# Macaron block: half-step feed-forward layers around causal latent-key attention

A Trainium2 kernel in raw Bass, and a series of changes to it. Each change is traced through the code, then its result is given.

The kernel runs rounds `t` from -2 to `B`. In one round it prepares batch t + 2 (norms, feed-forward, queries, keys), finds score maxima for batch t + 1, attends batch t and closes batch t - 1. PE fills PSUM banks by front units, `max_unit`, scores and `weigh_latents`; ACT and DVE read them back, Pool builds masks and scale factors, and SP (ACT too, for the first keys) stacks queries and keys by DMA. Causality of the score maxima comes from extra rows `KS:KC` of the operands, where `mask_q` and `mask_k` multiply to a large negative score for later keys. Counted semaphores such as `f_full`, `f_free`, `w_pe` and `w_dve` order all engines, with a fixed number of increments per round or per setup step.

## The inputs

The reference program's inputs, by name, type and shape:

~~~text
L0_attn_x_bld: float32 [16, 512, 128]
L0_attn_Wq: float32 [128, 16, 64]
L0_attn_Wkv_down: float32 [128, 32]
L0_attn_Wk_up: float32 [32, 16, 64]
L0_attn_Wv_up: float32 [32, 16, 64]
L0_attn_Wout: float32 [16, 64, 128]
L0_ffn_kernel: float32 [128, 128]
L0_ffn_bias: float32 [128]
L0_ffn_a: float32 [128, 16]
L0_ffn_b: float32 [16, 128]
~~~

## The kernel

This version passes the check below. Parts that the changes do not touch are left out, as marked.

~~~python
from contextlib import ExitStack
import concourse.bass as bass
from concourse import mybir
F32 = mybir.dt.float32
F32R = mybir.dt.float32r
ALU = mybir.AluOpType
ACT = mybir.ActivationFunctionType
AX = mybir.AxisListType
P = 128
B, L, D = 16, 512, 128
H, HD, LD = 16, 64, 32
RANK = 16
TT = L // P
HG = P // LD
G = H // HG
EPS = 1e-5
QMAX = 7.0
ROUND = 1.5 * 2.0 ** 23
KS = 3 * LD
QUINT = 5
MASK_ROWS = -(-P // QUINT)
STEP_BITS = 26
KC = KS + MASK_ROWS
KM = KC + 1
KEY_BLOCKS = 8
MASK_STEPS = 2 * QUINT + 8 + 2 * TT
DIAG_BLOCK = [5, 6, 0, 4]
PLAIN_BLOCK = [1, 2, 3, 7]
F_UNITS = 9
HALF = H // 2
RING = 3
MAX_TILES = HALF * TT
HALF_UNITS = ([unit for h in (0, 4, 2, 6) for unit in (
    [(h, 3)], [(h, 2), (h, 0)], [(h + 1, 3)], [(h + 1, 2), (h + 1, 0)], [(h, 1), (h + 1, 1)])])
PAIR_UNITS = len(HALF_UNITS) // 2
A_DELAY = 4
A_ORDER = ([(0, u) for u in HALF_UNITS] + [(1, u) for u in HALF_UNITS[:A_DELAY]] + [(0, None)]
           + [(1, u) for u in HALF_UNITS[A_DELAY:]] + [(1, None)])
A_UNITS = len(A_ORDER)
MAX_T = [A_ORDER.index((half, None)) for half in range(2)]
LAST_OF_HALF = [max(v for v, (of, u) in enumerate(A_ORDER) if of == half and u) for half in range(2)]
T_UNITS = 3
EARLY_MASKS = 2
STEPS = G * TT
SHARED = [L // (L - P * j) for j in range(TT)]
SHARED = [n - n % 2 if n > 1 else 1 for n in SHARED]
GROUP_SCORES = sum(HG // n for n in SHARED)
SCORES = G * GROUP_SCORES
DMA = 16
Q_DMAS = 3 * HG // 2
def wait_batch(eng, sem, t, off, per, k):
    if isinstance(t, int):
        if t * per + off * per + k > 0:
            eng.wait_ge(sem, t * per + off * per + k)
    else:
        eng.wait_ge(sem, t * per + (off * per + k))
def nth(par):
    return DMA // 2, DMA - DMA // 2 * par
A_AT = [[], [0], [0, 3, 4, 5], [2], [0, 1, 2, 2, 4], [0, 4], [1], [2, 5], [1, 1, 2], [0, 2, 4, 5], [0, 2, 3, 5], [], [0, 2, 2, 3], [3, 5], [0, 0, 2, 5], [0, 0, 0, 3]]
assert sum(len(at) for at in A_AT) == A_UNITS - 1 and len(A_AT) == STEPS
FIRST_A_AT = [[], [0], [0, 3, 4, 5], [2], [0, 1, 2, 2, 4], [0, 4], [1], [2, 5], [1, 1, 2], [0, 2, 4, 5], [0, 2, 3, 5], [], [0, 2, 2, 3], [3, 5], [0, 0, 2, 5], [0, 0, 0, 3]]
assert [sum(len(at) for at in table) for table in (A_AT, FIRST_A_AT)] == [A_UNITS - 1] * 2
assert len(FIRST_A_AT) == STEPS
def units_at(t):
    return FIRST_A_AT if t == -1 else A_AT
def units_of(t, s):
    table = units_at(t)
    first = sum(len(at) for at in table[:s])
    return list(range(first, first + len(table[s])))
def score_unit(s, e):
    g, j = divmod(s, TT)
    return g * GROUP_SCORES + sum(HG // n for n in SHARED[:j]) + e // SHARED[j]
FRONT_AT = [0, 1, 4, 5, 8, 9, 11, 13, 14]
FIRST_FRONT_AT = [0, 1, 4, 5, 8, 9, 11, 13, 14]
MASK_AT = [1, 4, 7, 10]
TAIL_AT = [7, 10, 12]
LAG = 2
WEIGH = [[], [3, 2], [2], [2]]
WEIGH_SLOT = [0, 1, 1, 0]
WEIGH_ONES = [[], [2], [6], []]
PARTS = 2
ADD_AT = [(1, 0, 2, 0), (1, 1, 3, 0), (2, 0, 3, 1), (2, 1, 4, 0)]
NORM_AT = [4, 10]
NORM_TILES = [[0, 1], [2, 3], [], []]
FIRST_TILES = [[0], [1], [2], [3]]
SCALE_AT = [4, 5, 6, 6]
LAST_WEIGH = [[], [3, 2], [], [3, 2]]
LAST_ONES = [[], [2, 5], [], []]
BUSY = [1, 6, 9, 1]
LAST_ADD_AT = [(1, 0, 3), (1, 1, 3), (2, 0, 4), (2, 1, 4)]
WIDE_FROM = GROUP_SCORES
Y_READ = max(lag for r, lags in enumerate(WEIGH) for lag in lags if (r - lag) % TT == TT - 1)
INVERT_AT = [2]
SPREAD_AT = [4, 5]
ADDED = [1, 2]
DEN_PARTS = [3, 0]
def macaron_block(nc, x, wq, wkv_down, wk_up, wv_up, wout, ffn_w, ffn_bias, ffn_a, ffn_b, out):
    ctx = ExitStack()
    with ctx:
        def sb(name, shape, dt=F32):
            return ctx.enter_context(nc.sbuf_tensor(name, shape, dt))
        def sem(name):
            return ctx.enter_context(nc.semaphore(name))
# ... lines 104 to 113 left out
        half_bias = sb("half_bias", [P, D])
        identity = sb("identity", [P, P])
        ones = sb("ones", [P, P])
        neg_half = sb("neg_half", [P, TT])
        group_ones = sb("group_ones", [P, G * TT, LD])
        wq_t = sb("wq_t", [P, H // 2, D])
        wk_t = sb("wk_t", [P, H // 2, LD])
        wv_t = sb("wv_t", [P, H // 2, LD])
        a_t = sb("a_t", [RANK, P])
        w_query = sb("w_query", [P, H // 2, 2, LD])
        w_out = sb("w_out", [P, G, D])
        w_ffn = sb("w_ffn", [P, D])
        absmax = sb("absmax", [P, 4])
        quant = sb("quant", [P, 2, D])
        x_in = sb("x_in", [P, 2, TT, D])
        xb = sb("xb", [P, TT, D])
        x1 = sb("x1", [P, 2, TT, D])
        x1_back = sb("x1_back", [P, TT, D])
        x2 = sb("x2", [P, TT, D])
        x2b = sb("x2b", [P, TT, D])
# ... lines 134 to 138 left out
        f_shift = sb("f_shift", [P, 2, TT])
        first_shift = sb("first_shift", [P, 2, TT])
        t_stats = sb("t_stats", [P, TT, 6])
        t_mv = sb("t_mv", [P, TT, 2])
        t_var = sb("t_var", [P, TT])
        t_rstd = sb("t_rstd", [P, TT])
        t_shift = sb("t_shift", [P, 2, TT])
        xn = sb("xn", [P, TT, D])
        xn_t = sb("xn_t", [P, L])
        xn3 = sb("xn3", [P, TT, D])
        xn3_t = sb("xn3_t", [P, L])
        q_high = sb("q_high", [P, G, L], F32R)
        q_low = sb("q_low", [P, G, L], F32R)
        lat_staged = sb("lat_staged", [P, TT, LD])
        keys_staged = sb("keys_staged", [KS, L], F32R)
        q_stack = [sb(f"q_stack{i}", [KM, H, L], F32R) for i in range(2)]
        keys = [sb(f"keys{i}", [KM, KEY_BLOCKS, P], F32R) for i in range(2)]
        lat = [sb(f"lat{i}", [P, TT, LD]) for i in range(2)]
        maxima = sb("maxima", [P, H * TT])
# ... lines 158 to 164 left out
        banks = [ctx.enter_context(nc.psum_tensor(f"bank{i}", [P, L], F32)) for i in range(8)]
# ... lines 166 to 169 left out
        def score_bank(t, u):
            if t == B - 1 and u >= WIDE_FROM:
                return wide_scores[(u - WIDE_FROM) % len(wide_scores)]
            return (score0, score1)[u % 2]
        def out_tile(t, i):
            if t == B:
                return (*ring, aux)[i][:, 0:D]
            return aux[:, i * D:(i + 1) * D]
# ... lines 178 to 186 left out
        x_loaded = [sem("x_loaded0"), sem("x_loaded1")]
        xb_made = sem("xb_made")
        f_dve = sem("f_dve")
        f_moments = sem("f_moments")
        f_pool = sem("f_pool")
        f_rstd_made = sem("f_rstd_made")
        f_normed = sem("f_normed")
        f_full = sem("f_full")
        f_free = sem("f_free")
        qh_made = sem("qh_made")
        kh_made = sem("kh_made")
        x1_saved = [sem("x1_saved0"), sem("x1_saved1")]
        x1_loaded = sem("x1_loaded")
        q_stacked = [[sem(f"q_stacked{half}{pair}") for pair in range(2)] for half in range(2)]
        keys_landed = sem("keys_landed")
        lat_landed = sem("lat_landed")
        a_full = sem("a_full")
        a_free = sem("a_free")
        max_made = sem("max_made")
# ... lines 206 to 231 left out
        def wait_batch_alone(eng, sem, t, off, per, k):
            wait_batch(eng, sem, t, off, per, k)
            eng.sem_inc(waits_passed, 1)
        def probs_of(s):
            return later_probs[s % TT - 1] if s % TT else first_probs[s // TT % 2]
        def stages(t):
            known = isinstance(t, int)
            return [not known or 0 <= t + off < B for off in (0, 1, 2, -1)]
        def is_first(t):
            return isinstance(t, int) and t == -2
        def front_bank(t, u):
            own = (score0, score1, y_bank, den_bank)
            return own[u - 3] if is_first(t) and 3 <= u < 3 + G else aux
        def rounds(eng, one_round):
            for t in range(-2, B + 1):
                one_round(t, t % 2)
        def stack_head(eng, par, half, e):
            g0 = 2 * half
            for part, src in enumerate((q_high, q_high, q_low)):
                dst = q_stack[par][part * LD:(part + 1) * LD, g0 * HG:(g0 + 2) * HG, :]
                dst = dst.rearrange("c (g e) l -> c g e l", e=HG)[:, :, e, :]
                eng.dma_start(dst.bitcast(F32), src[e * LD:(e + 1) * LD, g0:g0 + 2, :].bitcast(F32)).then_inc(q_stacked[half][e // 2], DMA)
        def place_keys(eng, par):
            staged = keys_staged[:].rearrange("c (b k) -> c b k", k=P).bitcast(F32)
            for to, of in ((slice(1, 5), slice(0, 4)), (slice(5, 7), slice(0, 2)), (slice(0, 8, 7), slice(2, 4))):
                eng.dma_start(keys[par][0:KS, to, :].bitcast(F32), staged[:, of, :]).then_inc(keys_landed, DMA)
        block = ctx.enter_context(nc.Block())
        @block.sync
        def _(sp):
# ... lines 261 to 268 left out
            ):
                sp.dma_start(dst, src).then_inc(late_loaded, DMA)
            def one_round(t, par):
                attend, top, prep, end = stages(t)
                front_at = FIRST_FRONT_AT if t == -1 else FRONT_AT
                def place_max(half):
                    wait_batch_alone(sp, a_free, t, 1 - half, A_UNITS, MAX_T[half] + 1)
                    dst = q_stack[(1 + half + par) % 2][KC:KM, half * HALF:(half + 1) * HALF, :]
                    sp.dma_start(dst.rearrange("o h (i q) -> o (h i) q", q=P).bitcast(F32),
                                 max_t[half][:].bitcast(F32)).then_inc(max_landed[half], DMA)
                if attend:
                    place_max(1)
                if top:
                    wait_batch_alone(sp, f_free, t, 1, F_UNITS, 9)
                    wait_batch_alone(sp, pv_done, t, -1, STEPS, STEPS)
                    sp.dma_start(lat[1 - par][:], lat_staged[:]).then_inc(lat_landed, DMA)
# ... lines 285 to 292 left out
                if prep:
                    wait_batch_alone(sp, f_free, t, 2, F_UNITS, 2)
                    sp.dma_start(out_tiles[t + 2], x1[:, par]).then_inc(x1_saved[par], DMA)
                def stack_queries(half):
                    wait_batch_alone(sp, f_free, t, 2, F_UNITS, 3 + 2 * (half + 1))
                    wait_batch_alone(sp, s_full, t, 0, SCORES, SCORES // 2 * (half + 1))
                    for e in range(HG):
                        stack_head(sp, par, half, e)
# ... lines 301 to 307 left out
                if prep:
                    if not is_first(t):
                        wait_batch_alone(sp, f_free, t, 2, F_UNITS, 8)
                        wait_batch_alone(sp, s_full, t, 0, SCORES, SCORES)
                        place_keys(sp, par)
# ... lines 313 to 318 left out
        def _(pool):
            nc.gpsimd.memset(identity[:], 0.0).then_inc(const_made, 1)
            nc.gpsimd.memset(ones[:], 1.0).then_inc(const_made, 1)
            nc.gpsimd.memset(neg_half[:], -0.5).then_inc(const_made, 1)
            nc.gpsimd.memset(group_ones[:], 0.0).then_inc(const_made, 1)
            pool.wait_ge(const_made, 4)
            nc.gpsimd.affine_select(out=identity[:], in_=identity[:], compare_op=ALU.not_equal, fill=1.0, base=0,
                                    pattern=[[-1, P]], channel_multiplier=1).then_inc(const_made, 1)
            pool.wait_ge(const_made, 5)
            for r in range(QUINT):
                nc.gpsimd.memset(mask_q[:, r::QUINT], 2.0 ** (STEP_BITS * (2 - r))).then_inc(mask_made, 1)
            pool.wait_ge(mask_made, QUINT)
            nc.gpsimd.affine_select(out=mask_q, in_=mask_q, compare_op=ALU.is_ge, fill=0.0, base=0,
                                    pattern=[[1, P]], channel_multiplier=-QUINT).then_inc(mask_made, 1)
            pool.wait_ge(mask_made, QUINT + 1)
            nc.gpsimd.affine_select(out=mask_q, in_=mask_q, compare_op=ALU.is_ge, fill=0.0, base=QUINT - 1,
                                    pattern=[[-1, P]], channel_multiplier=QUINT).then_inc(mask_made, 1)
            pool.wait_ge(mask_made, QUINT + 2)
            def mask_keys():
                base = QUINT + 2
                pool.wait_ge(xb_made, 1)
                for i in range(2):
                    nc.gpsimd.memset(keys[i][KS:KM].bitcast(F32), 1.0).then_inc(mask_made, 1)
                for r in range(QUINT):
                    nc.gpsimd.memset(mask_k[:, r::QUINT], -2.0 ** (STEP_BITS * (r - 2) - 6)).then_inc(mask_made, 1)
                pool.wait_ge(mask_made, base + 2 + QUINT)
                nc.gpsimd.affine_select(out=mask_k, in_=mask_k, compare_op=ALU.is_ge, fill=-2.0 ** 74, base=QUINT - 1,
                                        pattern=[[-1, P]], channel_multiplier=QUINT).then_inc(mask_made, 1)
                pool.wait_ge(mask_made, base + 3 + QUINT)
            def place_masks():
                base = QUINT + 2
                pool.wait_ge(f_rstd_made, 2)
                for i in range(2):
                    nc.gpsimd.memset(keys[i][KS:KC].bitcast(F32), 0.0).then_inc(mask_made, 1)
                pool.wait_ge(mask_made, base + 5 + QUINT)
                nc.gpsimd.affine_select(out=mask_k, in_=mask_k, compare_op=ALU.is_ge, fill=0.0, base=0,
                                        pattern=[[1, P]], channel_multiplier=-QUINT).then_inc(mask_made, 1)
                pool.wait_ge(mask_made, base + 6 + QUINT)
                for i in range(2):
                    for block in DIAG_BLOCK:
                        nc.gpsimd.tensor_copy(keys[i][KS:KC, block, :], mask_k).then_inc(mask_made, 1)
                pool.wait_ge(mask_made, MASK_STEPS)
            def select_rows():
                for of in range(G * TT):
                    nc.gpsimd.memset(group_ones[:, of, of::G * TT], 1.0).then_inc(ones_made, 1)
                pool.wait_ge(ones_made, G * TT)
            def one_round(t, par):
                attend, top, prep, end = stages(t)
                front_at = FIRST_FRONT_AT if t == -1 else FRONT_AT
                def scale_and_bias(moments, per, off, mv, var, rstd, shift, chain, links, done):
                    wait_batch_alone(pool, moments, t, off, per, per)
                    nc.gpsimd.tensor_scalar(var, mv[:, :, 1], EPS, None, ALU.add).then_inc(chain, 1)
                    nc.gpsimd.tensor_scalar(shift[:, 0], mv[:, :, 0], -1.0, None, ALU.mult).then_inc(chain, 1)
                    wait_batch(pool, chain, t, off, links, links - 1)
                    nc.gpsimd.tensor_tensor(rstd, var, neg_half[:], ALU.pow).then_inc(chain, 1)
                    wait_batch(pool, chain, t, off, links, links)
                    nc.gpsimd.tensor_tensor(shift[:, 1], shift[:, 0], rstd, ALU.mult).then_inc(done, 1)
                def first_rstd(off):
                    wait_batch_alone(pool, f_moments, t, off, 2, 1)
                    nc.gpsimd.tensor_scalar(f_var[:, 0], f_mv[:, 0, :, 1], EPS, None, ALU.add).then_inc(f_pool, 1)
                    nc.gpsimd.tensor_scalar(first_shift[:, 0], f_mv[:, 0, :, 0], -1.0, None, ALU.mult).then_inc(f_pool, 1)
                    wait_batch(pool, f_pool, t, off, 6, 2)
                    nc.gpsimd.tensor_tensor(f_rstd[:, 0], f_var[:, 0], neg_half[:], ALU.pow).then_inc(f_pool, 1)
                    wait_batch(pool, f_pool, t, off, 6, 3)
                    nc.gpsimd.tensor_tensor(first_shift[:, 1], first_shift[:, 0], f_rstd[:, 0], ALU.mult).then_inc(f_rstd_made, 1)
                def close_y(i):
                    tile = slice(i * P, (i + 1) * P)
                    wait_batch(pool, y_free, t, -1, G, G)
                    wait_batch(pool, den_made, t, -1, G, i + 1)
                    nc.gpsimd.tensor_tensor(y_norm[:, :, tile], y_sb[:, :, tile], y_norm[:, :, tile],
                                            ALU.mult).then_inc(y_normed, 1)
                def add_probs(off, g, j, part):
                    turn = PARTS * (g * len(ADDED) + ADDED.index(j)) + part
                    wait_batch(pool, pv_done, t, off, STEPS, g * TT + 1)
                    wait_batch(pool, p_ready, t, off, STEPS, g * TT + j + 1)
                    if j != ADDED[0]:
                        wait_batch(pool, added, t, off, PARTS * G * len(ADDED), turn - PARTS + 1)
                    heads = slice(part * HG // PARTS, (part + 1) * HG // PARTS)
                    total = first_probs[g % 2][:, heads, j * P:L]
                    nc.gpsimd.tensor_tensor(total, total, later_probs[j - 1][:, heads], ALU.add).then_inc(added, 1)
                def adds(s, behind):
                    for j, part, step, at in ADD_AT:
                        if at == behind and (s - step) % TT == 0:
                            if s >= step and attend and t < B - 1:
                                add_probs(0, (s - step) // TT, j, part)
                            if s < step and end and t < B:
                                add_probs(-1, (s - step + STEPS) // TT, j, part)
                def scale_y(g):
                    wait_batch(pool, den_made, t, -1, G, g + 1)
                    if g == 0:
                        wait_batch(pool, y_free, t, -1, G, G)
                    nc.gpsimd.tensor_tensor(y_norm[:, g, :], y_sb[:, g, :], y_norm[:, g, :], ALU.mult).then_inc(y_normed, 1)
                for s in range(STEPS):
                    if is_first(t) and s == 0:
# ... lines 413 to 436 left out
                    if is_first(t) and s == 0:
                        pool.wait_ge(w_dve, 3)
                        pool.wait_ge(bias_loaded, DMA)
                        nc.gpsimd.tensor_scalar(half_bias[:], half_bias[:], 0.5, None, ALU.mult).then_inc(const_made, 1)
                        pool.wait_ge(const_made, 6)
                    if prep and s == 0:
                        wait_batch(pool, f_free, t, 1, F_UNITS, 2)
                        nc.gpsimd.tensor_tensor(xb[:], x_in[:, par], half_bias[:, None, :].broadcast_to([P, TT, D]),
                                                ALU.add).then_inc(xb_made, 1)
# ... lines 446 to 456 left out
        def _(act):
# ... lines 458 to 464 left out
            def mask_queries(i, g):
                heads = q_stack[i][KS:KC, g * HG:(g + 1) * HG, :].rearrange("r h (i q) -> r (h i) q", q=P)
                nc.scalar.activation(heads, mask_q[:, None, :].broadcast_to([MASK_ROWS, HG * TT, P]),
                                     ACT.Copy).then_inc(mask_kept, 1)
            act.wait_ge(mask_made, QUINT + 2)
            for g in range(EARLY_MASKS):
                mask_queries(0, g)
# ... lines 472 to 477 left out
            def one_round(t, par):
# ... lines 479 to 497 left out
                def read_y(off, g):
                    wait_batch(act, pv_done, t, off, STEPS, TT * (g + 1))
                    wait_batch(act, y_normed, t, off - 1, G, g + 1)
                    nc.scalar.activation(y_sb[:, g, :], y_bank[:], ACT.Copy).then_inc(y_free, 1)
                def normalise(s, e):
                    for i in NORM_TILES[e] if prep and s == NORM_AT[0] else []:
# ... lines 504 to 525 left out
                for s in range(STEPS):
                    if t == -1:
                        for g in range(G):
                            if s == MASK_AT[g]:
                                mask_queries(1, g)
                    if end and s - 1 == TAIL_AT[1]:
                        wait_batch(act, t_full, t, -1, T_UNITS, 2)
                        nc.scalar.activation(xn3_t[:], aux[:], ACT.Copy).then_inc(t_free, 1)
                    if prep and s - 1 in front_at:
                        u = front_at.index(s - 1)
                        wait_batch(act, f_full, t, 2, F_UNITS, u + 1)
                        if u in (0, 2):
                            nc.scalar.activation(xn_t[:], front_bank(t, u)[:], ACT.Copy).then_inc(f_free, 1)
                            if is_first(t) and u == 0:
                                for g in range(EARLY_MASKS, G):
                                    mask_queries(0, g)
                        elif 3 <= u < 3 + G:
                            for stacked in q_stacked[(u - 3) // 2]:
                                wait_batch(act, stacked, t, 2, Q_DMAS * DMA, 0)
                            nc.scalar.activation(q_high[:, u - 3, :], front_bank(t, u)[:], ACT.Copy).then_inc(qh_made, 1)
                        elif u == 3 + G:
                            wait_batch(act, keys_landed, t, 2, DMA, 0)
                            nc.scalar.activation(keys_staged[:], front_bank(t, u)[0:KS, :], ACT.Copy).then_inc(kh_made, 1)
                        elif u == 4 + G:
                            wait_batch(act, lat_landed, t, 2, DMA, 0)
                            nc.scalar.activation(lat_staged[:].rearrange("p i c -> p (i c)"), front_bank(t, u)[:, 0:TT * LD],
                                                 ACT.Copy).then_inc(f_free, 1)
                    if attend:
                        exp(s, 0)
# ... lines 555 to 568 left out
                if is_first(t):
                    act.wait_ge(f_free, 8)
                    place_keys(act, par)
            rounds(act, one_round)
        @block.tensor
        def _(pe):
            pe.wait_ge(ffn_loaded, 3 * DMA)
            pe.wait_ge(const_made, 5)
            nc.tensor.transpose(score0[0:RANK, 0:P], a_in[:], identity[:])
            pe.wait_ge(w_dve, 1)
            nc.tensor.transpose(score1[0:1, 0:P], absmax[:, 0:1], identity[:]).then_inc(w_pe, 1)
            pe.wait_ge(w_dve, 2)
            nc.tensor.matmul(score0[:, 0:D], a_t[:], b_in[:], start=True, stop=True)
            nc.tensor.matmul(score1[:, 0:1], ones[0:1, :], absmax[0:1, 2:3], start=True, stop=True).then_inc(w_pe, 1)
            pe.wait_ge(w_loaded, 2 * DMA)
            for j in range(H // 2):
# ... lines 585 to 587 left out
            def query_products():
                pe.wait_ge(w_dve, 4)
                for j in range(H // 2):
                    for odd in range(2):
                        rows = slice(odd * HD, (odd + 1) * HD)
                        last = nc.tensor.matmul(ring[odd][:, j * LD:(j + 1) * LD], wq_t[rows, j, :], wk_t[rows, j, :],
                                                start=True, stop=True)
                last.then_inc(w_pe, 1)
            def value_products():
                for j in range(H // 2):
                    last = nc.tensor.transpose(ring[2][:, j * LD:(j + 1) * LD], wv_in[:, j * P:(j + 1) * P],
                                               identity[0:LD, 0:LD])
                last.then_inc(w_pe, 1)
                pe.wait_ge(w_dve, 6)
                pe.wait_ge(f_free, 3 + G)
                for j in range(H // 2):
                    for odd, o_bank in enumerate((y_bank, den_bank)):
                        rows = slice(odd * HD, (odd + 1) * HD)
                        e, g = (2 * j + odd) % HG, (2 * j + odd) // HG
                        last = nc.tensor.matmul(o_bank[e * LD:(e + 1) * LD, g * D:(g + 1) * D], wv_t[rows, j, :],
                                                wout_in[rows, j, :], start=True, stop=True)
                last.then_inc(w_pe, 1)
            def one_round(t, par):
                attend, top, prep, end = stages(t)
                front_at = FIRST_FRONT_AT if t == -1 else FRONT_AT
                def score(s, e):
# ... lines 614 to 627 left out
                    nc.tensor.matmul(score_bank(t, u)[:, 0:heads * n], keys[par][:, PLAIN_BLOCK[j], :],
                                     q_stack[par][:, first:first + heads, j * P:L], start=True, stop=True).then_inc(s_full, 1)
                def weigh_latents(off, s):
                    g, j = divmod(s, TT)
                    wait_batch(pe, p_ready, t, off, STEPS, s + 1)
                    if s == 0:
                        wait_batch(pe, lat_landed, t, off, DMA, DMA)
                    if j == 0:
                        wait_batch(pe, y_free, t, off, G, g)
                    for e in range(HG):
                        last = nc.tensor.matmul(y_bank[e * LD:(e + 1) * LD, j * P:L], lat[(par + off) % 2][:, j, :],
                                         probs_of(s)[:, e, 0:L - P * j], start=(j == 0), stop=(j == TT - 1))
                    last.then_inc(pv_done, 1)
# ... lines 641 to 659 left out
                def max_unit(v):
# ... lines 661 to 665 left out
                    if unit is None:
                        wait_batch(pe, max_made, t, off, 2, half + 1)
                        nc.tensor.transpose(bank[0:MAX_TILES, 0:P], maxima[:, half * MAX_TILES:(half + 1) * MAX_TILES],
                                            identity[:]).then_inc(a_full, 1)
                        return
                    if unit in (HALF_UNITS[0], HALF_UNITS[PAIR_UNITS]):
                        wait_batch(pe, q_stacked[half][HALF_UNITS.index(unit) // PAIR_UNITS], t, 1, Q_DMAS * DMA, Q_DMAS * DMA)
                    if v == 0:
                        wait_batch(pe, keys_landed, t, 1, 3 * DMA, 3 * DMA)
                        if isinstance(t, int) and t == -1:
                            pe.wait_ge(mask_kept, G)
                            pe.wait_ge(mask_made, 2 * QUINT + 8 + TT)
                        if t == 0:
                            pe.wait_ge(mask_kept, 2 * G)
                    col = 0
                    for h, j in unit:
# ... lines 682 to 690 left out
                        last = nc.tensor.matmul(bank[:, col:col + n], q_stack[1 - par][0:KC, half * HALF + h, j * P:(j + 1) * P],
                                                keys[1 - par][0:KC, blocks, :], start=True, stop=True)
                        col += n
                    last.then_inc(a_full, 1)
                def front_unit(u):
                    bank = front_bank(t, u)
                    if is_first(t) and u == 1:
                        pe.wait_ge(w_dve, 3)
                    if is_first(t) and u == 3 + G:
                        pe.wait_ge(late_loaded, 5 * DMA)
                    if is_first(t) and 3 <= u <= 3 + G:
                        pe.wait_ge(w_dve, 5)
                        pe.wait_ge(f_free, 3)
                    else:
                        wait_batch(pe, f_free, t, 2, F_UNITS, u)
                    turns = sum(s <= front_at[u] for s in TAIL_AT)
                    if end:
                        wait_batch(pe, t_free, t, -1, T_UNITS, turns)
                    if u in (0, 2):
                        wait_batch(pe, f_normed, t, 2, 2, 1 + u // 2)
                        for i in range(TT):
                            last = nc.tensor.transpose(bank[:, i * P:(i + 1) * P], xn[:, i, :], identity[:])
                    elif u == 1:
                        for i in range(TT):
                            last = nc.tensor.matmul(bank[:, i * D:(i + 1) * D], xn_t[:, i * P:(i + 1) * P], w_ffn[:],
                                                    start=True, stop=True)
                    elif u < 7:
                        w = w_query[:, 2 * (u - 3):2 * (u - 2)].rearrange("p j e c -> p (j e c)")
                        last = nc.tensor.matmul(bank[:], w, xn_t[:], start=True, stop=True)
                    elif u == 7:
                        last = nc.tensor.matmul(bank[0:KS, :], wkv3[:].rearrange("p r c -> p (r c)"), xn_t[:],
                                                start=True, stop=True)
                    else:
                        for i in range(TT):
                            last = nc.tensor.matmul(bank[:, i * LD:(i + 1) * LD], xn_t[:, i * P:(i + 1) * P],
                                                    wkv3[:, 0, :], start=True, stop=True)
                    last.then_inc(f_full, 1)
                def tail_waits(u):
                    wait_batch(pe, t_free, t, -1, T_UNITS, u)
                    if prep:
                        turns = sum(s < TAIL_AT[u] for s in front_at)
                        wait_batch(pe, f_free, t, 2, F_UNITS, turns)
                    elif u == 0:
                        pe.wait_ge(f_free, F_UNITS * B)
                def stay_busy(n):
                    pe.wait_ge(exp_done, B * SCORES)
                    for _ in range(n):
                        nc.tensor.matmul(score1[:, 0:L // 2], identity[:], wq_in[:, 0:L // 2], start=True, stop=True)
                def stay_busy_by_columns(n):
                    pe.wait_ge(exp_done, B * SCORES)
                    for i in range(n):
                        for e in range(HG):
                            nc.tensor.matmul(score1[e * LD:(e + 1) * LD, 0:L], identity[:, e * LD:(e + 1) * LD],
                                             wq_in[:, 0:L], start=True, stop=True)
# ... lines 745 to 794 left out
                    def max_units(slot):
                        for v, at in zip(tiles, units_at(t)[s]):
                            if at == slot:
                                max_unit(v)
# ... lines 799 to 833 left out
        def _(dve):
            dve.wait_ge(ffn_loaded, 3 * DMA)
            nc.vector.tensor_reduce(absmax[:, 0:1], ffn_in[:], AX.X, ALU.max, apply_absolute_value=True).then_inc(w_dve, 1)
            chain = [0]
            def link(ins):
                chain[0] += 1
                ins.then_inc(w_chain, 1)
                dve.wait_ge(w_chain, chain[0])
            dve.wait_ge(w_pe, 1)
            link(nc.vector.tensor_reduce(absmax[0:1, 1:2], score1[0:1, 0:P], AX.X, ALU.max))
            nc.vector.tensor_scalar(absmax[0:1, 2:3], absmax[0:1, 1:2], 1.0 / QMAX, None, ALU.mult)
            nc.vector.tensor_copy(a_t[:], score0[0:RANK, 0:P]).then_inc(w_dve, 1)
            dve.wait_ge(x_loaded[0], DMA)
            for i in range(TT):
# ... lines 848 to 859 left out
            link(nc.vector.tensor_tensor(quant[:, 1], score0[:, 0:D], quant[:, 0], ALU.add))
            nc.vector.tensor_scalar(w_ffn[:], quant[:, 1], 0.5, None, ALU.mult).then_inc(w_dve, 1)
            dve.wait_ge(w_pe, 3)
            for i in range(2):
                nc.vector.tensor_copy(wq_t[:, i * 4:(i + 1) * 4, :].rearrange("p j d -> p (j d)"), ring[i][:])
            nc.vector.tensor_copy(wk_t[:].rearrange("p j c -> p (j c)"), ring[2][:, 0:H // 2 * LD]).then_inc(w_dve, 1)
            def keep_queries():
                dve.wait_ge(w_pe, 4)
                for odd in range(2):
                    last = nc.vector.tensor_scalar(w_query[:, :, odd, :],
                                                   ring[odd][:, 0:H // 2 * LD].rearrange("p (j c) -> p j c", c=LD),
                                                   HD ** -0.5, None, ALU.mult)
                last.then_inc(w_dve, 1)
            def keep_values():
                dve.wait_ge(w_pe, 5)
                nc.vector.tensor_copy(wv_t[:].rearrange("p j c -> p (j c)"), ring[2][:, 0:H // 2 * LD]).then_inc(w_dve, 1)
                dve.wait_ge(w_pe, 6)
                for odd, o_bank in enumerate((y_bank, den_bank)):
                    for e in (odd, odd + 2):
                        rows = slice(e * LD, (e + 1) * LD)
                        last = nc.vector.tensor_copy(w_out[rows].rearrange("p g o -> p (g o)"), o_bank[rows, :])
                last.then_inc(w_dve, 1)
            def one_round(t, par):
                attend, top, prep, end = stages(t)
                front_at = FIRST_FRONT_AT if t == -1 else FRONT_AT
                def statistics(src, stats, chain):
                    for i in range(TT):
                        last = nc.vector.bn_stats(stats[:, i, :], src[:, i, :])
                    last.then_inc(chain, 1)
                def moments(stats, mv, chain, per, k, off, done):
                    wait_batch_alone(dve, chain, t, off, per, k)
                    for i in range(TT):
                        last = nc.vector.bn_aggr(mv[:, i, :], stats[:, i, :])
                    last.then_inc(done, 1)
                def max_unit(v):
# ... lines 895 to 899 left out
                    if unit is None:
                        wait_batch(dve, max_landed[half], t, 1 - half, DMA, 0)
                        nc.vector.tensor_scalar(max_t[half][:], bank[0:MAX_TILES, 0:P], -1.0, None, ALU.mult).then_inc(a_free, 1)
                        return
                    h, j = half * HALF + unit[0][0], unit[0][1]
# ... lines 905 to 917 left out
                def last_adds(s):
                    for j, part, step in LAST_ADD_AT:
                        if (s - step) % TT == 0 and t + (0 if s >= step else -1) == B - 1:
                            off, g = (0, (s - step) // TT) if s >= step else (-1, (s - step + STEPS) // TT)
                            turn = PARTS * (g * len(ADDED) + ADDED.index(j)) + part
                            wait_batch(dve, pv_done, t, off, STEPS, g * TT + 1)
                            wait_batch(dve, p_ready, t, off, STEPS, g * TT + j + 1)
                            wait_batch(dve, added, t, off, PARTS * G * len(ADDED), turn - PARTS + 1)
                            heads = slice(part * HG // PARTS, (part + 1) * HG // PARTS)
                            total = first_probs[g % 2][:, heads, j * P:L]
                            nc.vector.tensor_tensor(total, total, later_probs[j - 1][:, heads], ALU.add).then_inc(added, 1)
                def next_statistics():
                    wait_batch(dve, x_loaded[1 - par], t, 3, *nth(1 - par))
                    statistics(x_in[:, 1 - par], f_stats[:, 0], f_dve)
                    moments(f_stats[:, 0], f_mv[:, 0], f_dve, 2, 1, 3, f_moments)
                def invert():
                    wait_batch(dve, den_done, t, -1, 2 * G, 2 * G)
                    nc.vector.reciprocal(den_inv[:], den_bank[:, 0:P]).then_inc(den_free, 1)
                def spread(g):
                    if g == 0:
                        wait_batch_alone(dve, den_free, t, -1, 1, 1)
                    for i in range(TT):
                        last = nc.vector.stream_shuffle(y_norm[:, g, i * P:(i + 1) * P], den_inv[:], [g * TT + i] * LD)
                    last.then_inc(den_made, 1)
                def closing():
                    invert()
                    wait_batch_alone(dve, den_free, t, -1, 1, 1)
                    for i in range(TT):
# ... lines 946 to 949 left out
                        if i % 2:
                            wait_batch(dve, den_made, t, -1, G, i + 1)
                            wait_batch(dve, y_free, t, -1, G, G)
                            nc.vector.tensor_tensor(y_norm[:, :, tile], y_sb[:, :, tile], y_norm[:, :, tile],
                                                    ALU.mult).then_inc(y_closed, 1)
                    wait_batch(dve, x1_loaded, t, -1, DMA, DMA)
                    for i in range(TT - 1):
# ... lines 957 to 968 left out
                for s in range(STEPS):
                    tiles = units_of(t, s) if top else []
                    if prep and s == front_at[1] + 1:
# ... lines 972 to 974 left out
                        nc.vector.tensor_tensor(x1[:, par].rearrange("p i d -> p (i d)"), aux[:],
                                                xb[:].rearrange("p i d -> p (i d)"), ALU.add).then_inc(f_free, 1)
                    if attend and end and s == TAIL_AT[0] + 1:
                        wait_batch(dve, t_full, t, -1, T_UNITS, 1)
# ... lines 979 to 989 left out
                    if t + 3 < B and s == STEPS - 3 and not is_first(t):
                        next_statistics()
                    if prep and s == front_at[1] + 1:
                        wait_batch(dve, f_free, t, 2, F_UNITS, 2)
                        statistics(x1[:, par], f_stats[:, 1], f_dve)
                        moments(f_stats[:, 1], f_mv[:, 1], f_dve, 2, 2, 2, f_moments)
                    if is_first(t) and s == front_at[1] + 1:
                        next_statistics()
                        keep_queries()
                    if attend and end and s == TAIL_AT[0] + 1:
                        wait_batch(dve, t_free, t, -1, T_UNITS, 1)
                        statistics(x2, t_stats, t_dve)
                        moments(t_stats, t_mv, t_dve, 1, 1, -1, t_moments)
                    if prep and s - 1 in front_at[3:3 + G]:
                        g = front_at.index(s - 1) - 3
                        wait_batch(dve, qh_made, t, 2, G, g + 1)
                        nc.vector.tensor_tensor(q_low[:, g, :], front_bank(t, 3 + g)[:], q_high[:, g, :].bitcast(F32),
                                                ALU.subtract).then_inc(f_free, 1)
                    if prep and s == front_at[3 + G] + 1:
                        wait_batch(dve, kh_made, t, 2, 1, 1)
                        low = keys_staged[LD:2 * LD, :]
                        nc.vector.tensor_tensor(low, front_bank(t, 3 + G)[LD:2 * LD, :], low.bitcast(F32),
                                                ALU.subtract).then_inc(f_free, 1)
                    if is_first(t) and s == front_at[4 + G] + 1:
                        keep_values()
# ... lines 1015 to 1032 left out
_INS = ['L0_attn_x_bld', 'L0_attn_Wq', 'L0_attn_Wkv_down', 'L0_attn_Wk_up', 'L0_attn_Wv_up', 'L0_attn_Wout',
        'L0_ffn_kernel', 'L0_ffn_bias', 'L0_ffn_a', 'L0_ffn_b']
_OUTS = [((16, 512, 128), 'float32')]
def kernel(**inputs):
# ... lines 1037 to 1042 left out
    for name in _INS:
        a = _np.ascontiguousarray(inputs[name])
        arrays[f"in_{name}_dram"] = a
        args.append(nc.dram_tensor(f"in_{name}_dram", a.shape, _mybir.dt.from_np(a.dtype), kind="ExternalInput").ap())
    for i, (shape, dtype) in enumerate(_OUTS):
        dt = _mybir.dt.from_np(_np.dtype(dtype))
        args.append(nc.dram_tensor(f"out_{i}_dram", shape, dt, kind="ExternalOutput").ap())
# ... lines 1050 to 1054 left out
~~~

## The check

Each version is built for the chip and then run in the instruction-level simulator with its race detector on. The run must end, and the outputs must be finite and agree with the reference within bounds. A version can fail by a data race (a PSUM bank conflict among them), a semaphore race, a deadlock, NaN or inf, wrong values, a read of memory that it has not written, or a refusal by the build. The simulator fills memory that was never written with NaN and refuses most reads of bytes that still belong to an earlier tile.

## Change 1, to the kernel above

This one passes the check and is taken as given; a later change starts from it.

~~~diff
--- before.py
+++ after.py
@@ -121,6 +121,11 @@
         wv_t = sb("wv_t", [P, H // 2, LD])
         a_t = sb("a_t", [RANK, P])
         w_query = sb("w_query", [P, H // 2, 2, LD])
+        query_high = sb("query_high", [P, H // 2, 2, LD], F32R)
+        query_low = sb("query_low", [P, H // 2, 2, LD], F32R)
+        wkv_high = sb("wkv_high", [P, KS], F32R)
+        wkv_low = sb("wkv_low", [P, KS], F32R)
+        pair_sum = sb("pair_sum", [2 * LD, LD], F32R)
         w_out = sb("w_out", [P, G, D])
         w_ffn = sb("w_ffn", [P, D])
         absmax = sb("absmax", [P, 4])
~~~

## Change 2, on top of change 1

~~~diff
--- before.py
+++ after.py
@@ -150,6 +150,8 @@
         t_shift = sb("t_shift", [P, 2, TT])
         xn = sb("xn", [P, TT, D])
         xn_t = sb("xn_t", [P, L])
+        x_high = sb("x_high", [P, L], F32R)
+        x_low = sb("x_low", [P, L], F32R)
         xn3 = sb("xn3", [P, TT, D])
         xn3_t = sb("xn3_t", [P, L])
         q_high = sb("q_high", [P, G, L], F32R)
@@ -198,6 +200,7 @@
         f_normed = sem("f_normed")
         f_full = sem("f_full")
         f_free = sem("f_free")
+        xh_made = sem("xh_made")
         qh_made = sem("qh_made")
         kh_made = sem("kh_made")
         x1_saved = [sem("x1_saved0"), sem("x1_saved1")]
@@ -539,11 +542,13 @@
                     if prep and s - 1 in front_at:
                         u = front_at.index(s - 1)
                         wait_batch(act, f_full, t, 2, F_UNITS, u + 1)
-                        if u in (0, 2):
+                        if u == 0:
                             nc.scalar.activation(xn_t[:], front_bank(t, u)[:], ACT.Copy).then_inc(f_free, 1)
-                            if is_first(t) and u == 0:
+                            if is_first(t):
                                 for g in range(EARLY_MASKS, G):
                                     mask_queries(0, g)
+                        elif u == 2:
+                            nc.scalar.activation(x_high[:], front_bank(t, u)[:], ACT.Copy).then_inc(xh_made, 1)
                         elif 3 <= u < 3 + G:
                             for stacked in q_stacked[(u - 3) // 2]:
                                 wait_batch(act, stacked, t, 2, Q_DMAS * DMA, 0)
@@ -603,7 +608,7 @@
                     last = nc.tensor.transpose(ring[2][:, j * LD:(j + 1) * LD], wv_in[:, j * P:(j + 1) * P],
                                                identity[0:LD, 0:LD])
                 last.then_inc(w_pe, 1)
-                pe.wait_ge(w_dve, 6)
+                pe.wait_ge(w_dve, 7)
                 pe.wait_ge(f_free, 3 + G)
                 for j in range(H // 2):
                     for odd, o_bank in enumerate((y_bank, den_bank)):
@@ -702,6 +707,8 @@
                     if is_first(t) and u == 1:
                         pe.wait_ge(w_dve, 3)
                     if is_first(t) and u == 3 + G:
+                        pe.wait_ge(w_dve, 6)
+                    if is_first(t) and u == 4 + G:
                         pe.wait_ge(late_loaded, 5 * DMA)
                     if is_first(t) and 3 <= u <= 3 + G:
                         pe.wait_ge(w_dve, 5)
@@ -719,16 +726,20 @@
                         for i in range(TT):
                             last = nc.tensor.matmul(bank[:, i * D:(i + 1) * D], xn_t[:, i * P:(i + 1) * P], w_ffn[:],
                                                     start=True, stop=True)
-                    elif u < 7:
-                        w = w_query[:, 2 * (u - 3):2 * (u - 2)].rearrange("p j e c -> p (j e c)")
-                        last = nc.tensor.matmul(bank[:], w, xn_t[:], start=True, stop=True)
-                    elif u == 7:
-                        last = nc.tensor.matmul(bank[0:KS, :], wkv3[:].rearrange("p r c -> p (r c)"), xn_t[:],
-                                                start=True, stop=True)
+                    elif u < 8:
+                        if u < 7:
+                            out = bank[:]
+                            high, low = (w[:, 2 * (u - 3):2 * (u - 2)].rearrange("p j e c -> p (j e c)")
+                                         for w in (query_high, query_low))
+                        else:
+                            out, high, low = bank[0:KS, :], wkv_high[:], wkv_low[:]
+                        nc.tensor.matmul(out, low, x_high[:], start=True, stop=False)
+                        nc.tensor.matmul(out, high, x_high[:], start=False, stop=False)
+                        last = nc.tensor.matmul(out, high, x_low[:], start=False, stop=True)
                     else:
                         for i in range(TT):
-                            last = nc.tensor.matmul(bank[:, i * LD:(i + 1) * LD], xn_t[:, i * P:(i + 1) * P],
-                                                    wkv3[:, 0, :], start=True, stop=True)
+                            last = nc.tensor.matmul(bank[:, i * LD:(i + 1) * LD], keys_staged[0:2 * LD, i * P:(i + 1) * P],
+                                                    pair_sum[:], start=True, stop=True)
                     last.then_inc(f_full, 1)
                 def tail_waits(u):
                     wait_batch(pe, t_free, t, -1, T_UNITS, u)
@@ -871,10 +882,21 @@
             def keep_queries():
                 dve.wait_ge(w_pe, 4)
                 for odd in range(2):
-                    last = nc.vector.tensor_scalar(w_query[:, :, odd, :],
-                                                   ring[odd][:, 0:H // 2 * LD].rearrange("p (j c) -> p j c", c=LD),
-                                                   HD ** -0.5, None, ALU.mult)
-                last.then_inc(w_dve, 1)
+                    ins = nc.vector.tensor_scalar(w_query[:, :, odd, :],
+                                                  ring[odd][:, 0:H // 2 * LD].rearrange("p (j c) -> p j c", c=LD),
+                                                  HD ** -0.5, None, ALU.mult)
+                link(ins)
+                link(nc.vector.tensor_copy(query_high[:], w_query[:]))
+                nc.vector.tensor_tensor(query_low[:], w_query[:], query_high[:].bitcast(F32),
+                                        ALU.subtract).then_inc(w_dve, 1)
+            def split_keys():
+                dve.wait_ge(late_loaded, 5 * DMA)
+                dve.wait_ge(const_made, 5)
+                nc.vector.tensor_copy(pair_sum[0:LD], identity[0:LD, 0:LD])
+                nc.vector.tensor_copy(pair_sum[LD:2 * LD], identity[LD:2 * LD, LD:2 * LD])
+                kv = wkv3[:].rearrange("p r c -> p (r c)")
+                link(nc.vector.tensor_copy(wkv_high[:], kv))
+                nc.vector.tensor_tensor(wkv_low[:], kv, wkv_high[:].bitcast(F32), ALU.subtract).then_inc(w_dve, 1)
             def keep_values():
                 dve.wait_ge(w_pe, 5)
                 nc.vector.tensor_copy(wv_t[:].rearrange("p j c -> p (j c)"), ring[2][:, 0:H // 2 * LD]).then_inc(w_dve, 1)
@@ -1001,6 +1023,12 @@
                     if is_first(t) and s == front_at[1] + 1:
                         next_statistics()
                         keep_queries()
+                    if is_first(t) and s == front_at[3] + 1:
+                        split_keys()
+                    if prep and s == front_at[2] + 1:
+                        wait_batch(dve, xh_made, t, 2, 1, 1)
+                        nc.vector.tensor_tensor(x_low[:], front_bank(t, 2)[:], x_high[:].bitcast(F32),
+                                                ALU.subtract).then_inc(f_free, 1)
                     if attend and end and s == TAIL_AT[0] + 1:
                         wait_batch(dve, t_free, t, -1, T_UNITS, 1)
                         statistics(x2, t_stats, t_dve)
~~~

The query and key projections become three-term products of split F32R operands, and the latents are summed from keys_staged through pair_sum. Two things are to be checked: whether every wait on w_dve still names the increment that covers its data once split_keys adds one, and whether x_high and x_low are complete before units 3 to 7 read them and read before the next round overwrites them.

`w_dve` rises in DVE's program order: 1 to 4 before the rounds, 5 at `query_low` (s = 2 of the first round), 6 at `wkv_low` in `split_keys` (s = 6), 7 at `wv_t` in `keep_values` (s = 15). `pe.wait_ge(w_dve, 6)` stands before unit 7, which reads `wkv_high` and `wkv_low`, and `value_products` waits for 7. The printed waits up to 5 keep their meaning, and 5 covers both query halves. `split_keys` waits only for `late_loaded`, `const_made` and its own chain, so unit 7 is released.

ACT writes `x_high` and raises `xh_made`; DVE waits for that, writes `x_low` and makes the third `f_free` increment in ACT's stead. Units 3 to 7 wait for at least that third increment. In the next round ACT overwrites `x_high` only after `f_full` counts that round's unit 2. Matmuls complete in program order (the Trainium skill, "TensorE: Matmul & The Clock Gate"), so unit 7 has read both halves by then. Unit 8 waits for `f_free` 8, which follows the low rows of `keys_staged`.

Verdict: it passes the check.

Result: the version passed the check.

## Change 3, to the kernel above

~~~diff
--- before.py
+++ after.py
@@ -19,7 +19,7 @@
 KS = 3 * LD
 QUINT = 5
 MASK_ROWS = -(-P // QUINT)
-STEP_BITS = 26
+STEP_BITS = 50
 KC = KS + MASK_ROWS
 KM = KC + 1
 KEY_BLOCKS = 8
~~~

The change raises STEP_BITS from 26 to 50, which widens the powers of two in mask_q and mask_k and leaves the fill of -2.0 ** 74 alone. Two things are to be checked: whether that fill times the smallest mask_q value still suppresses every later key, and whether the largest mask products leave the scores and maxima usable in fp32.

`mask_q` holds 2^(50·(2 - r)) at query 5·row + r of its row, so its values run from 2^100 at r = 0 down to 2^-100 at r = 4. A key beyond the query's group carries the fill `-2.0 ** 74`. At r = 4 the product is -2^-26, which suppresses nothing, so the maxima of those queries would take in later keys.

At r = 0 the same fill gives -2^174. Inside a group, a key d places after its query gets -2^(50·d - 6): -2^94 at d = 2, but -2^144 at d = 3 and -2^194 at d = 4. The fp32 range ends below 2^128.

`max_unit` meets these products in round -1. After its waits on `mask_kept` and `mask_made`, its matmul multiplies rows `0:KC` of `q_stack[1 - par]` and `keys[1 - par]` into a PSUM bank. Infinite elements land there before any attention output exists, so the overflow is met first.

Verdict: it produces NaN or inf.

Result: the version produced NaN or inf.

~~~text
NonfiniteError: bank0 has 1650 nonfinite elements, 2.5177001953125%
~~~

## Change 4, to the kernel above

~~~diff
--- before.py
+++ after.py
@@ -19,7 +19,7 @@
 KS = 3 * LD
 QUINT = 5
 MASK_ROWS = -(-P // QUINT)
-STEP_BITS = 26
+STEP_BITS = 50
 KC = KS + MASK_ROWS
 KM = KC + 1
 KEY_BLOCKS = 8
@@ -340,9 +340,9 @@
                 for i in range(2):
                     nc.gpsimd.memset(keys[i][KS:KM].bitcast(F32), 1.0).then_inc(mask_made, 1)
                 for r in range(QUINT):
-                    nc.gpsimd.memset(mask_k[:, r::QUINT], -2.0 ** (STEP_BITS * (r - 2) - 6)).then_inc(mask_made, 1)
+                    nc.gpsimd.memset(mask_k[:, r::QUINT], -2.0 ** (STEP_BITS * (r - 2) - 26)).then_inc(mask_made, 1)
                 pool.wait_ge(mask_made, base + 2 + QUINT)
-                nc.gpsimd.affine_select(out=mask_k, in_=mask_k, compare_op=ALU.is_ge, fill=-2.0 ** 74, base=QUINT - 1,
+                nc.gpsimd.affine_select(out=mask_k, in_=mask_k, compare_op=ALU.is_ge, fill=-2.0 ** 120, base=QUINT - 1,
                                         pattern=[[-1, P]], channel_multiplier=QUINT).then_inc(mask_made, 1)
                 pool.wait_ge(mask_made, base + 3 + QUINT)
             def place_masks():
~~~

The change raises STEP_BITS to 50, lowers the exponent offset in mask_k from -6 to -26 and makes the fill -2.0 ** 120. Two things are to be checked: whether mask products beyond the fp32 range pass through the matmul and the maxima without a NaN, and whether every mask_q and mask_k constant is a normal fp32 number and every later key stays suppressed.

Query 5·row + r holds 2^(50·(2 - r)) in `mask_q`. The fill `-2.0 ** 120` becomes -2^220 at r = 0 and -2^170 at r = 1. Inside a group, a key d places later gets -2^(50·d - 26): -2^124 at d = 3 fits, -2^174 at d = 4 does not, since fp32 ends below 2^128. In round -1 the matmul of `max_unit` over rows `0:KC` therefore writes -inf into its PSUM bank, and the check fails a version for inf.

No NaN need follow: a query's own key gets only -2^-26, so each maximum is finite. What is broken is the check's rule on inf.

The exponents in `mask_k` are -126, -76, -26, 24 and 74, and 2^-126 is the smallest normal fp32 number; `mask_q` spans 2^-100 to 2^100. The weakest suppression is -2^24 inside a group and 2^120 · 2^-100 = 2^20 beyond it, so this place holds.

Verdict: it produces NaN or inf.

Result: the version produced NaN or inf.

~~~text
NonfiniteError: bank0 has 3175 nonfinite elements, 4.84466552734375%
~~~

## Change 5, on top of change 2

~~~diff
--- before.py
+++ after.py
@@ -707,8 +707,6 @@
                     if is_first(t) and u == 1:
                         pe.wait_ge(w_dve, 3)
                     if is_first(t) and u == 3 + G:
-                        pe.wait_ge(w_dve, 6)
-                    if is_first(t) and u == 4 + G:
                         pe.wait_ge(late_loaded, 5 * DMA)
                     if is_first(t) and 3 <= u <= 3 + G:
                         pe.wait_ge(w_dve, 5)
~~~

The first-round wait for w_dve to reach 6 before unit 3 + G is removed, and the late_loaded wait returns from unit 4 + G to unit 3 + G. Two things are to be checked: whether a remaining wait orders the reads of wkv_high and wkv_low after their writes in split_keys, and whether pair_sum is written before unit 4 + G reads it.

Before unit 7 in the first round PE now waits for `late_loaded` 5 * DMA, `w_dve` 5 and `f_free` 3. DVE makes `w_dve` 5 with `query_low` at s = 2 and `f_free` 3 with `x_low` at s = 5. It calls `split_keys` at s = 6, and its last instruction, the subtraction into `wkv_low`, makes `w_dve` 6, for which nothing ahead of unit 7 waits. `split_keys` itself starts behind the same `late_loaded` value, so that load can release both engines at once.

Unit 7 opens with `nc.tensor.matmul(out, low, x_high[:], start=True, stop=False)`, where `low` is `wkv_low[:]`. Both DVE counts it waits for were reached before `split_keys` began, so PE can read `wkv_low` while DVE is still four instructions away from finishing it. That is a race on `wkv_low`, and on `wkv_high` in the next matmul.

`pair_sum` is safe. Unit 8 waits for `f_free` 8, made by DVE's key subtraction at s = 14, after `split_keys`; the VectorE queue is strict FIFO (the Trainium skill, "PSUM — Partial Sum Buffer").

Verdict: it fails with a data race.

Result: the version failed with a data race.

~~~text
RaceCondition: Single-core race (core 0)
READ(wkv_low) without proper synchronization with prior op WRITE(wkv_low) which is DVE instruction #48, but this READ is only synchronized with DVE instructions through #44.
Prior Instruction I-13769 : DVE TensorTensor wait:S[w_chain]>=10 out=[dt.float32r@wkv_low_set:[[96, 128], [1, 96]]] in=[dt.float32@wkv3_set:[[96, 128], [1, 96]], dt.float32@wkv_high_set:[[96, 128], [1, 96]]] op=AluOpType.subtract  update:S[w_dve]++1
Current Instruction I-6321 :  PE Matmult wait:S[f_free]>=3 out=[dt.float32@bank3_set:[[512, 96], [1, 512]]] in=[dt.float32r@x_high_set:[[512, 128], [1, 512]], dt.float32r@wkv_low_set:[[96, 128], [1, 96]]] start_tensor_calc=True stop_tensor_calc=False tile_size=(128, 128) tile_position=(0, 0) 
~~~

## Change 6, on top of change 2

~~~diff
--- before.py
+++ after.py
@@ -608,7 +608,7 @@
                     last = nc.tensor.transpose(ring[2][:, j * LD:(j + 1) * LD], wv_in[:, j * P:(j + 1) * P],
                                                identity[0:LD, 0:LD])
                 last.then_inc(w_pe, 1)
-                pe.wait_ge(w_dve, 7)
+                pe.wait_ge(w_dve, 6)
                 pe.wait_ge(f_free, 3 + G)
                 for j in range(H // 2):
                     for odd, o_bank in enumerate((y_bank, den_bank)):
~~~

In value_products, the wait ahead of the products of wv_t and wout_in is lowered from w_dve 7 to w_dve 6. Two things are to be checked: whether w_dve at 6, with the f_free wait, implies that keep_values has written wv_t, and whether y_bank and den_bank have been read by their front units before these products overwrite them.

With `split_keys` in the program, `w_dve` reaches 5 at `query_low` (s = 2), 6 at `wkv_low` (s = 6) and 7 at the `wv_t` copy in `keep_values` (s = 15). `f_free` 3 + G = 7 is made by the `q_low` subtraction for unit 6, at s = 12. Both values that `value_products` now waits for are thus reached before DVE comes to the `wv_t` copy.

That copy waits for `w_pe` 5, the increment on the last transpose into `ring[2]`. The matmuls with `wv_t[rows, j, :]` stand directly behind those transposes on PE. Once the transposes are done, PE may read `wv_t` while DVE is only starting to write it. DVE's wait covers the transposes and no matmul after them, and PE's waits cover no write of `wv_t`, so read and write are unordered in both directions.

`y_bank` and `den_bank` are the first-round banks of units 5 and 6. Their last reads, `q_low` for g = 2 and g = 3, make `f_free` 6 and 7, so that overwrite is ordered. The race on `wv_t` remains.

Verdict: it fails with a data race.

Result: the version failed with a data race.

~~~text
RaceCondition: Single-core race (core 0)
WRITE(wv_t) without proper synchronization with prior op READ(wv_t) which is PE instruction #76, but this WRITE is only synchronized with PE instructions through #75.
Prior Instruction I-6340 :  PE Matmult wait:S[f_free]>=7 out=[dt.float32@bank6_set:[[512, 32], [1, 128]]] in=[dt.float32@wout_in_set:[[1024, 64], [1, 128]], dt.float32@wv_t_set:[[256, 64], [1, 32]]] start_tensor_calc=True stop_tensor_calc=True tile_size=(64, 32) tile_position=(0, 0) 
Current Instruction I-13782 : DVE TensorCopy wait:S[w_pe]>=5 out=[dt.float32@wv_t_set:[[256, 128], [1, 256]]] in=[dt.float32@bank2_set:[[512, 128], [1, 256]]]  update:S[w_dve]++1
~~~

## Change 7, to the kernel above

~~~diff
--- before.py
+++ after.py
@@ -340,9 +340,9 @@
                 for i in range(2):
                     nc.gpsimd.memset(keys[i][KS:KM].bitcast(F32), 1.0).then_inc(mask_made, 1)
                 for r in range(QUINT):
-                    nc.gpsimd.memset(mask_k[:, r::QUINT], -2.0 ** (STEP_BITS * (r - 2) - 6)).then_inc(mask_made, 1)
+                    nc.gpsimd.memset(mask_k[:, r::QUINT], -2.0 ** (STEP_BITS * (r - 2) - 26)).then_inc(mask_made, 1)
                 pool.wait_ge(mask_made, base + 2 + QUINT)
-                nc.gpsimd.affine_select(out=mask_k, in_=mask_k, compare_op=ALU.is_ge, fill=-2.0 ** 74, base=QUINT - 1,
+                nc.gpsimd.affine_select(out=mask_k, in_=mask_k, compare_op=ALU.is_ge, fill=-2.0 ** 120, base=QUINT - 1,
                                         pattern=[[-1, P]], channel_multiplier=QUINT).then_inc(mask_made, 1)
                 pool.wait_ge(mask_made, base + 3 + QUINT)
             def place_masks():
~~~

The change lowers the exponent offset in mask_k from -6 to -26 and makes its fill -2.0 ** 120, with STEP_BITS left at 26. Two things are to be checked: whether a key one step after its query within the same QUINT group still receives a large enough negative score, and whether the fill times the largest mask_q value leads to no NaN downstream.

Query 5·row + r holds 2^(26·(2 - r)) in `mask_q`, and a key of residue r in the same group now holds -2^(26·(r - 2) - 26). A key d places after its query gets -2^(26·d - 26): -2^26 at d = 2, but only -1 at d = 1. A score lowered by 1 is not suppressed, so the next key leaks into the score maxima.

The largest `mask_q` value is 2^52 at r = 0, and the fill `-2.0 ** 120` turns it into -2^172; at r = 1 the product is -2^146. At r = 2 it is -2^120, which fits below 2^128. For row 0 alone, queries 0 and 1 overflow on all keys from 5 to 127.

In round -1 `max_unit` multiplies rows `0:KC` of `q_stack[1 - par]` and `keys[1 - par]`, so its PSUM bank receives -inf. A query's own key adds only -2^-26 and keeps the maximum finite, yet inf itself fails the check, and it arises before any finished output is written.

Verdict: it produces NaN or inf.

Result: the version produced NaN or inf.

~~~text
NonfiniteError: bank0 has 3150 nonfinite elements, 4.8065185546875%
~~~
